# Gated convolution and linear scan, layer norms, ternary-weight feed-forward

A Trainium2 kernel in raw Bass, and a series of changes to it. Each change is traced through the code, then its result is given.

The kernel works on tiles of TT = 512 rows in a software pipeline: in each step `s`, `tiles(s)` gives tile `n` to the input stage, `c` to convolution, scan and gate, `fa` to the feed-forward part and `e` to the final norm and residual sum. Every engine has its own instruction list, and within a step much of the work of VectorE, ScalarE and GpSimd is sorted by a position number before it is issued. For each channel block, ScalarE's `centre_tap` fills one of two `vl` slots, VectorE adds the other taps and runs `scan` in place, ScalarE's `d_conv` and VectorE's `y` build `yb`, and GpSimd's `keep_state` saves the last column in `carry`. SP loads inputs, stores results and transposes blocks out of the slots of `tp`. Only counting semaphores order the engines against each other.

## The inputs

The reference program's inputs, by name, type and shape:

~~~text
L0_attn_x: float32 [1, 8192, 512]
L0_attn_in_proj_w: float32 [512, 1024]
L0_attn_in_proj_b: float32 [1024]
L0_attn_conv_w: float32 [512, 1, 3]
L0_attn_conv_b: float32 [512]
L0_attn_logit_a: float32 [512]
L0_attn_ssm_b: float32 [512]
L0_attn_ssm_c: float32 [512]
L0_attn_ssm_d: float32 [512]
L0_attn_out_proj_w: float32 [512, 512]
L0_attn_out_proj_b: float32 [512]
L0_attn_ln_w: float32 [512]
L0_attn_ln_b: float32 [512]
L0_ffn_W1: float32 [2048, 512]
L0_ffn_b1: float32 [2048]
L0_ffn_W2: float32 [512, 2048]
L0_ffn_b2: float32 [512]
~~~

## The kernel

This version passes the check below. Parts that the changes do not touch are left out, as marked.

~~~python
from contextlib import ExitStack
import concourse.bass as bass
from concourse import mybir
P = 128
D = 512
TT = 512
NB = TT // P
KC = D // P
LAG = 3
X_SLOTS = 4
G_SLOTS = 3
H_SLOTS = 4
T_SLOTS = 4
EPS = 1e-5
ACT_SCALE = 2048.0
F32 = mybir.dt.float32
F32R = mybir.dt.float32r
F16 = mybir.dt.float16
U32 = mybir.dt.uint32
ALU = mybir.AluOpType
ACT = mybir.ActivationFunctionType
AX = mybir.AxisListType
BIN, CW, CB, LA, SB, SC, SD, B1 = 0, 8, 20, 24, 28, 32, 36, 40
NPAR = 56
A_SLOTS = 2 * NB
W_SLOTS = NB
AT_F_ADD, AT_F_STATS, AT_F_AGGR = 0.0, 0.8, 1.15
AT_F_NORM = (3.15, 3.45, 4.4, 5.0)
AT_FINISH = (3.1, 3.5, 5.0, 5.1)
AT_PAIR = (2.2, 5.0)
AT_LN1 = 9.0
AT_NORMS, AT_NORMS_END = 7.7, 6.7
AT_T3_HI = (15.2, 15.6, 17.1, 17.3)
AT_T3_LO = (15.3, 15.7, 17.15, 17.35)
AT_T3_HI_END, AT_T3_LO_END = (14.15, 14.4, 15.3, 16.2), (14.17, 14.19, 15.4, 16.25)
AT_V = (8.9, 8.95, 16.3, 17.2)
AT_V_2 = (16.2, 16.3, 17.2, 17.3)
AT_FRONT_2, AT_T_LO_2 = (10.5, 11.5, 12.5, 13.5), (10.6, 11.6, 12.6, 13.6)
W_PAIRS, W_OUT, W_NORMS = 8, 12, 15
W_GPSIMD = (0, 1, 2, 3, 4, 5, 7, 13, *range(W_NORMS, 28, 2))
AT_W_PAIRS = (5.7, 6.5, 7.46, 7.48, 7.6, 7.7, 7.8, 7.9)
AT_SCALE_LAST = (10.3, 10.6, 11.3, 11.6)
AT_FRONT = (7.5, 7.6, 7.7, 7.8)
AT_T_LO = (7.55, 7.65, 7.75, 7.85)
ABS_AFTER_V = {(0, 0): range(0, 3), (0, 2): range(3, 6),
               (1, -1): range(6, 12), (1, 0): range(12, 14), (1, 1): range(14, 16)}
def at_w(i):
    if i < W_PAIRS:
        return AT_PAIR[0] + 1.5 + .45 * i
    if i < W_NORMS:
        return AT_NORMS + (-.1, 3.9, 6.9)[i - W_OUT]
    return .62 * (i - W_NORMS)
def run(items):
    for _, work in sorted(items, key=lambda item: item[0]):
        work()
def spread(at, step, works):
    return [(at + step * i, w) for i, w in enumerate(works)]
def build(nc, x, w_in, w_out, w1t, w2t, params, rows, out):
    T = x.shape[0]
    NT = T // TT
    FF = w1t.shape[1]
    FC = FF // P
    def half(n):
        return (9 if n is not None else 7) * FC // 16
    STEPS = range(-1, NT + 2)
# ... lines 66 to 71 left out
    NQ = FF // 512
    BQ = 512 // P
    chunks = [w1_d[i // KC, i % KC] for i in range(KC * NQ)] + [w2_d[c] for c in range(FC)]
    NCH = len(chunks)
    with ExitStack() as ctx:
        def sb(name, shape, dt=F32):
            return ctx.enter_context(nc.sbuf_tensor(name, shape, dt))
        def sem(name):
            return ctx.enter_context(nc.semaphore(name))
# ... lines 81 to 83 left out
        wo_lo = sb("wo_lo", [P, KC, D], F32R)
        w1 = sb("w1", [P, KC, FF], F16)
        w2 = sb("w2", [P, FC, D], F16)
        row = sb("row", [P, 4, D])
        ob_row, lnw_row, lnb_row, b2_row = (row[:, i, :] for i in range(4))
        ident = sb("ident", [P, P])
        par = sb("par", [P, NPAR])
        xs = sb("xs", [P, X_SLOTS, NB, D])
        xn = sb("xn", [P, D])
        tp = sb("tp", [P, T_SLOTS, 2, D], F16)
        hb = sb("hb", [P, NB, D])
        x1T = sb("x1T", [P, 2, 2 * KC, TT], F16)
        x3T = sb("x3T", [P, 2 * KC, TT], F16)
        vb = sb("vb", [P, 2 * KC * (TT + 2)])
        v = vb[:, :].rearrange("p (s k t) -> p s k t", s=2, k=KC)
        wf = vb[:, 0:KC * 2 * D].rearrange("p (k n) -> p k n", k=KC)
        vl = sb("vl", [P, 2, TT])
        yb = sb("yb", [P, KC, TT])
        g_hi = sb("g_hi", [P, KC, TT], F32R)
        g_lo = sb("g_lo", [P, KC, TT], F32R)
        gg = sb("gg", [P, G_SLOTS, TT])
        wch = xs[:, X_SLOTS - 2:, :, :].rearrange("p s j d -> p (s j) d")
        h_hi = sb("h_hi", [P, H_SLOTS, TT], F16)
        h_lo = sb("h_lo", [P, H_SLOTS, TT], F16)
        bn = sb("bn", [P, 5, NB, 6])
        mv = sb("mv", [P, 5, NB, 2])
        ve = sb("ve", [P, 5, NB])
        rs1 = sb("rs1", [P, 4, NB])
        nm1 = sb("nm1", [P, 4, NB])
        rsc = sb("rsc", [P, 3, NB])
        c0 = sb("c0", [P, 4, NB])
        rs4 = sb("rs4", [P, NB])
        nm4 = sb("nm4", [P, NB])
        mhalf = sb("mhalf", [P, NB])
        carry = sb("carry", [P, KC])
        tmp4 = sb("tmp4", [P, 3, NB])
        ones = sb("ones", [P, P])
# ... lines 121 to 124 left out
        bu_sig = sb("bu_sig", [P, KC])
        a_par = sb("a_par", [P, KC])
        cb_par = sb("cb_par", [P, KC])
        f_sc = sb("f_sc", [P, FC])
        f_inv = sb("f_inv", [P, FC])
# ... lines 130 to 132 left out
        misc = [ctx.enter_context(nc.psum_tensor(f"misc{i}", [P, 512], F32)) for i in range(2)]
        f1b = [ctx.enter_context(nc.psum_tensor(f"f1b{i}", [P, 512], F32)) for i in range(2)]
        f2b = [ctx.enter_context(nc.psum_tensor(f"f2b{i}", [P, 512], F32)) for i in range(NB)]
# ... lines 136 to 151 left out
        xn_ok, x1_hi, x1_lo, v_mm, v_ok = sem("xn_ok"), sem("x1_hi"), sem("x1_lo"), sem("v_mm"), sem("v_ok")
        transposed = [sem(f"transposed{i}") for i in range(T_SLOTS)]
        left_ok, right_ok = sem("left_ok"), sem("right_ok")
        tap1, tap0, tap2, scan_ok, carry_ok, dv_ok, y_ok, sy_ok, u_mm, g_ok, ghi_ok, glo_ok = (
            sem("tap1"), sem("tap0"), sem("tap2"), sem("scan_ok"), sem("carry_ok"), sem("dv_ok"),
            sem("y_ok"), sem("sy_ok"), sem("u_mm"), sem("g_ok"), sem("ghi_ok"), sem("glo_ok"))
        res_ok, resb_ok, o_mm, h_ok, a1_ok, a2_ok, x1_ok, n3_ok, x3_hi, x3_lo = (
            sem("res_ok"), sem("resb_ok"), sem("o_mm"), sem("h_ok"), sem("a1_ok"), sem("a2_ok"),
# ... lines 160 to 164 left out
        def tiles(s):
            return [t if 0 <= t < NT else None for t in (s - 2, s - 1, s + 1, s - 3)]
        groups = []
        for s in STEPS:
# ... lines 169 to 174 left out
            groups += us + os_ + vs
        misc_no = {g: i for i, g in enumerate(groups)}
        reader = {"u": g_ok, "v": v_ok, "o": h_ok}
        blocks = []
        for s in STEPS:
            _, c, n, _ = tiles(s)
            blocks += [("t1", n, j) for j in range(NB)] if n is not None else []
            blocks += [("t3", c, j) for j in range(NB)] if c is not None else []
        block_no = {b: i for i, b in enumerate(blocks)}
        def wait_transposed(eng, m):
            eng.wait_ge(transposed[m % T_SLOTS], 16 * (m // T_SLOTS + 1))
        def wait_tile(eng, kind, t):
            for j in range(NB - T_SLOTS, NB):
                wait_transposed(eng, block_no[kind, t, j])
        def bank(kind, t, i):
            if (kind, t) == ("u", 0):
                return f2b[i]
            return misc[misc_no[kind, t, i] % 2]
        def x3T_of(t):
            return x1T[:, t % 2] if t == NT - 2 else x3T
        def mean_var(ln):
            return mv[:, ln, :, :]
        def raw_stats(ln):
            return bn[:, ln, :, :]
        def sum_slot(i):
            return i % A_SLOTS, 16 * (i // A_SLOTS + 1)
        def conv_slot(i):
            return A_SLOTS - W_SLOTS + i % W_SLOTS, 16 * (NCH // A_SLOTS + i // W_SLOTS + 1)
        def chunk_dst(i):
            return w1[:, i % KC, (i // KC) * 512:(i // KC + 1) * 512] if i < NCH // 2 else w2[:, i - NCH // 2, :]
        def first_no(i):
            return len([q for q in range(i + 1) if (q in W_GPSIMD) == (i in W_GPSIMD)])
        def first_summand(eng, i, done):
            m, (slot, loaded) = i // (NCH // 2), conv_slot(i)
            eng.wait_ge(chunk_in[slot], loaded)
            eng.tensor_scalar(chunk_dst(i), wch[:, slot, :], thr[:, 2 + m:3 + m], 1.0,
                              ALU.is_ge, ALU.subtract).then_inc(done, 1)
        block = ctx.enter_context(nc.Block())
        @block.sync
        def _(sp):
# ... lines 215 to 223 left out
            def load_to_sum(i):
                if i >= A_SLOTS:
                    sp.wait_ge(abs_ok[i % 2], (i - A_SLOTS) // 2 + 1)
                slot, _ = sum_slot(i)
                sp.dma_start(wch[:, slot, :], chunks[i]).then_inc(chunk_in[slot], 16)
            def load_to_convert(i):
                if i < W_SLOTS:
                    sp.wait_ge(abs_ok[i % 2], (NCH - W_SLOTS + i) // 2 + 1)
                else:
                    sp.wait_ge(w_ok, i - W_SLOTS + 1)
                slot, _ = conv_slot(i)
                sp.dma_start(wch[:, slot, :], chunks[i]).then_inc(chunk_in[slot], 16)
            def store(t, j):
                if t < NT - 1:
                    sp.wait_ge(fin_ok, NB * t + j + 1)
                else:
                    sp.wait_ge(fin_last, j + 1)
                sp.dma_start(out_d[t, j], hb[:, j, :]).then_inc(out_st[j], 16)
            def transpose(kind, t, j):
                if kind == "t1":
                    dst, split = x1T[:, t % 2], x1_lo
                    if t > 1 and j == 0:
                        sp.wait_ge(u_mm, KC * (t - 1))
                else:
                    dst, split = x3T_of(t), x3_lo
                    if t == NT - 2 and j == 0:
                        sp.wait_ge(u_mm, KC * (t + 1))
                    elif t > 0 and j == 0:
                        sp.wait_ge(f1_mm, FC * min(t, NT - 2))
                r = block_no[kind, t, j] % T_SLOTS
                sp.wait_ge(split, NB * t + j + 1)
                sp.dma_start_transpose(dst[:, :, j * P:(j + 1) * P],
                                       tp[:, r].rearrange("p h d -> p (h d)")).then_inc(transposed[r], 16)
            def transposes(kind, t):
                for j in range(NB):
                    transpose(kind, t, j)
# ... lines 260 to 270 left out
            sp.dma_start(yb[:, :, :], w_out_d).then_inc(wout_in, 16)
            for j, part in enumerate((range(8, 12), range(12, 14), range(14, 16), range(16, NCH))):
                transpose("t1", 1, j)
                for i in part:
# ... lines 275 to 279 left out
            for i in range(W_SLOTS, 2 * W_SLOTS):
                load_to_convert(i)
            for j, i in enumerate(range(2 * W_SLOTS, 2 * W_SLOTS + NB)):
                transpose("t1", 2, j)
                load_to_convert(i)
# ... lines 285 to 306 left out
        def _(pe):
            def take(kind, t, i):
                m = misc_no[kind, t, i]
                if m >= 2:
                    k, t0, i0 = groups[m - 2]
                    pe.wait_ge(reader[k], 4 * t0 + i0 + 1)
                return bank(kind, t, i)
# ... lines 314 to 355 left out
            def f2(t, j):
                i = FC * t + j
                if j == 0 and t > 0:
                    pe.wait_ge(f_ok, NB * t)
                pe.wait_ge(hl_ok, i + 1)
# ... lines 361 to 367 left out
            def setup_in_proj():
                pe.wait_ge(pmx, KC + 1)
                pe.transpose(f2b[0][0:1, 0:P], wmax[:, 5:6], ident[:, :]).then_inc(pm1, 1)
                pe.wait_ge(pmx, KC + 2)
                pe.matmul(f2b[1][:, 0:1], ones[0:1, :], wrow[0:1, 0:1], start=True, stop=True).then_inc(pm1, 1)
# ... lines 373 to 420 left out
        def _(ve_):
            chain = [0]
            def link(ins):
                ins.then_inc(prep, 1)
                chain[0] += 1
                ve_.wait_ge(prep, chain[0])
            def stats(ln, t, j, src):
                if t > 0:
                    ve_.wait_ge(mv_ok[ln], NB * (t - 1) + j + 1)
                ve_.bn_stats(raw_stats(ln)[:, j, :], src).then_inc(bn_ok[ln], 1)
            def aggr(ln, t, j):
                ve_.wait_ge(bn_ok[ln], NB * t + j + 1)
                if t > 0:
                    ve_.wait_ge(rs_ok[ln], t)
                ve_.bn_aggr(mean_var(ln)[:, j, :], raw_stats(ln)[:, j, :]).then_inc(mv_ok[ln], 1)
            def lo(t, j):
                i = FC * t + j
                ve_.wait_ge(hh_ok, i + 1)
                ve_.scalar_tensor_tensor(out=h_lo[:, i % H_SLOTS, :], in0=gg[:, i % G_SLOTS, :],
                                         scalar=f_sc[:, j:j + 1], in1=h_hi[:, i % H_SLOTS, :],
                                         op0=ALU.mult, op1=ALU.subtract).then_inc(hl_ok, 1)
            def f_add(e, j):
                if e == NT - 1:
                    ve_.wait_ge(f2_sum, j + 1)
                elif j == 0:
                    ve_.wait_ge(f2_mm, FC * (e + 1))
                if e + 1 < NT:
                    ve_.wait_ge(x3_lo, NB * (e + 1) + j + 1)
                else:
                    ve_.wait_ge(out_st[j], 16 * e)
                ve_.tensor_tensor(hb[:, j, :], f2b[j][:, :], b2_row, ALU.add).then_inc(f_ok, 1)
            def f_stats(e, j):
                ve_.wait_ge(f_ok, NB * e + j + 1)
                stats(4, e, j, hb[:, j, :])
            def epilogue(e):
                return (spread(AT_F_ADD, .2, [lambda j=j: f_add(e, j) for j in range(NB)])
                        + spread(AT_F_STATS, .1, [lambda j=j: f_stats(e, j) for j in range(NB)])
                        + spread(AT_F_AGGR, .01, [lambda j=j: aggr(4, e, j) for j in range(NB)]))
            def ln1(n, at=AT_LN1):
                def st(j):
                    if n == 0:
                        ve_.wait_ge(x0_in[j], 16)
                    elif j == 0:
                        ve_.wait_ge(x_in[n % X_SLOTS], 16 * (n // X_SLOTS + (1 if n % X_SLOTS else 0)))
                    stats(0, n, j, xs[:, n % X_SLOTS, j, :])
                return (spread(at, .01, [lambda j=j: st(j) for j in range(NB)])
                        + spread(at + .04, .001, [lambda j=j: aggr(0, n, j) for j in range(NB)]))
            def conv_scan(c):
                def taps(b, first):
                    i = KC * c + b
                    if first:
                        ve_.wait_ge(tap1, i + 1)
                        if b == 0:
                            ve_.wait_ge(left_ok, c + 1)
                            ve_.wait_ge(right_ok, c + 1)
                        src, w, done = v[:, c % 2, b, 0:TT], par[:, CW + b:CW + b + 1], tap0
                    else:
                        ve_.wait_ge(tap0, i + 1)
                        src, w, done = v[:, c % 2, b, 2:TT + 2], par[:, CW + 8 + b:CW + 9 + b], tap2
                    dst = vl[:, i % 2, :]
                    ve_.scalar_tensor_tensor(out=dst, in0=src, scalar=w, in1=dst,
                                             op0=ALU.mult, op1=ALU.add).then_inc(done, 1)
                def scan(b):
                    i = KC * c + b
                    ve_.wait_ge(tap2, i + 1)
                    ve_.wait_ge(dv_ok, i + 1)
                    if c > 0:
                        ve_.wait_ge(carry_ok, i - KC + 1)
                    ve_.tensor_tensor_scan(out=vl[:, i % 2, :], data0=a_par[:, b:b + 1].to_broadcast([P, TT]),
                                           data1=vl[:, i % 2, :],
                                           initial=carry[:, b:b + 1] if c > 0 else 0.0,
                                           op0=ALU.mult, op1=ALU.add).then_inc(scan_ok, 1)
                def y(b):
                    i = KC * c + b
                    ve_.wait_ge(scan_ok, i + 1)
                    ve_.wait_ge(dv_ok, i + 1)
                    dst = yb[:, b, :]
                    ve_.scalar_tensor_tensor(out=dst, in0=vl[:, i % 2, :], scalar=cb_par[:, b:b + 1], in1=dst,
                                             op0=ALU.mult, op1=ALU.add).then_inc(y_ok, 1)
                items = []
                for b, at in zip(range(0, KC, 2), AT_PAIR):
                    items += spread(at, .2, [lambda b=b: taps(b, True), lambda b=b: taps(b + 1, True),
                                             lambda b=b: taps(b, False), lambda b=b: taps(b + 1, False)])
                    items += spread(at + .9, .4, [lambda b=b: scan(b), lambda b=b: scan(b + 1)])
                    items += spread(at + 1.8, .2, [lambda b=b: y(b), lambda b=b: y(b + 1)])
                return items
            def gate(c, b):
                i = KC * c + b
                ve_.wait_ge(sy_ok, i + 1)
                ve_.wait_ge(u_mm, i + 1)
                dst = yb[:, b, :]
                ve_.scalar_tensor_tensor(out=dst, in0=bank("u", c, b)[:, :], scalar=bu_sig[:, b:b + 1], in1=dst,
                                         op0=ALU.add, op1=ALU.mult).then_inc(g_ok, 1)
            def gate_lo(c, b):
                ve_.wait_ge(ghi_ok, KC * c + b + 1)
                ve_.tensor_tensor(g_lo[:, b, :], yb[:, b, :], g_hi[:, b, :].bitcast(F32),
                                  ALU.subtract).then_inc(glo_ok, 1)
            def t_lo(kind, t, j):
                src, ok, done = (xn[:, :], x1_hi, x1_lo) if kind == "t1" else (hb[:, j, :], x3_hi, x3_lo)
                r = block_no[kind, t, j] % T_SLOTS
                ve_.wait_ge(ok, NB * t + j + 1)
                ve_.scalar_tensor_tensor(out=tp[:, r, 1, :], in0=src, scalar=ACT_SCALE, in1=tp[:, r, 0, :],
                                         op0=ALU.mult, op1=ALU.subtract).then_inc(done, 1)
            def h_add(c, j):
                ve_.wait_ge(o_mm, NB * c + j + 1)
                ve_.wait_ge(resb_ok, NB * c + j + 1)
                ve_.scalar_tensor_tensor(out=hb[:, j, :], in0=bank("o", c, j)[:, :], scalar=inv_sig[:, 0:1],
                                         in1=hb[:, j, :], op0=ALU.mult, op1=ALU.add).then_inc(h_ok, 1)
            def h_stats(c, j):
                ve_.wait_ge(h_ok, NB * c + j + 1)
                stats(1, c, j, hb[:, j, :])
            def norms(c):
                xsl = xs[:, c % X_SLOTS]
                def a1(j):
                    if j == 0:
                        ve_.wait_ge(rs_ok[1], c + 1)
                    ve_.scalar_tensor_tensor(out=hb[:, j, :], in0=hb[:, j, :], scalar=mean_var(1)[:, j, 0:1],
                                             in1=lnw_row, op0=ALU.subtract, op1=ALU.mult).then_inc(a1_ok, 1)
                def a2(j):
                    ve_.wait_ge(a1_ok, NB * c + j + 1)
                    ve_.scalar_tensor_tensor(out=hb[:, j, :], in0=hb[:, j, :], scalar=rsc[:, 0, j:j + 1],
                                             in1=lnb_row, op0=ALU.mult, op1=ALU.add).then_inc(a2_ok, 1)
                def b_stats(j):
                    ve_.wait_ge(a2_ok, NB * c + j + 1)
                    stats(2, c, j, hb[:, j, :])
                def x1(j):
                    if j == 0:
                        ve_.wait_ge(rs_ok[2], c + 1)
                    ve_.scalar_tensor_tensor(out=xsl[:, j, :], in0=hb[:, j, :], scalar=rsc[:, 1, j:j + 1],
                                             in1=xsl[:, j, :], op0=ALU.mult, op1=ALU.add).then_inc(x1_ok, 1)
                def c_stats(j):
                    ve_.wait_ge(x1_ok, NB * c + j + 1)
                    stats(3, c, j, xsl[:, j, :])
                def n3(j):
                    if j == 0:
                        ve_.wait_ge(rs_ok[3], c + 1)
                    ve_.tensor_scalar(hb[:, j, :], xsl[:, j, :], mean_var(3)[:, j, 0:1], rsc[:, 2, j:j + 1],
                                      ALU.subtract, ALU.mult).then_inc(n3_ok, 1)
                kinds = [a1, a2, b_stats, lambda j: aggr(2, c, j), x1, c_stats, lambda j: aggr(3, c, j), n3]
                return spread(AT_NORMS if c < NT - 2 else AT_NORMS_END, .25, [lambda f=f, j=j: f(j) for f in kinds for j in range(NB)])
            def setup_in_proj():
                for k in range(KC):
# ... lines 563 to 581 left out
            def setup_split(part):
                for i in part:
                    k, hs = i % KC, (D if i < KC else 0)
                    ve_.wait_ge(win_h, i + 1)
                    ve_.scalar_tensor_tensor(out=win_lo[:, k, hs:hs + D], in0=wf[:, k, hs:hs + D],
                                             scalar=wmax[:, 7:8], in1=win_hi[:, k, hs:hs + D],
                                             op0=ALU.mult, op1=ALU.subtract).then_inc(win_l, 1)
            def setup_params():
                ve_.wait_ge(par_in, 16)
                link(ve_.tensor_scalar(bu_sig[:, :], par[:, BIN:BIN + KC], sig[:, 0:1], None, ALU.mult))
                link(ve_.tensor_tensor(cb_par[:, :], par[:, SC:SC + KC], par[:, SB:SB + KC], ALU.mult))
                ve_.wait_ge(tanh_ok, 1)
                ve_.tensor_scalar(a_par[:, :], a_par[:, :], 1.0, 0.5, ALU.add, ALU.mult).then_inc(a_ok, 1)
                ve_.wait_ge(a_ok, 1)
                link(ve_.tensor_scalar(f_inv[:, :].bitcast(U32), par[:, B1:B1 + FC].bitcast(U32), 0x7FFFFFFF, None,
# ... lines 597 to 602 left out
            def setup_out_proj(k):
                ve_.wait_ge(wo_h, k + 1)
                ve_.tensor_tensor(wo_lo[:, k, :], yb[:, k, :], wo_hi[:, k, :].bitcast(F32),
                                  ALU.subtract).then_inc(wo_l, 1)
# ... lines 607 to 616 left out
            def abs_sum(i):
                slot, loaded = sum_slot(i)
                ve_.wait_ge(chunk_in[slot], loaded)
                ve_.tensor_reduce(asum[:, i:i + 1], wch[:, slot, :], AX.X, ALU.add,
                                  apply_absolute_value=True).then_inc(abs_ok[1], 1)
# ... lines 622 to 630 left out
            for s in STEPS:
                fa, c, n, e = tiles(s)
                items = []
                if e is not None:
                    items += epilogue(e)
                if n is not None and s > 2:
                    items += ln1(n)
                if c is not None:
                    items += conv_scan(c)
                if s == 1:
                    for b, at in zip(range(0, KC, 2), AT_PAIR):
                        items += spread(at + 2.1, .1, [lambda b=b: gate(c, b), lambda b=b: gate(c, b + 1),
                                                       lambda b=b: gate_lo(c, b), lambda b=b: gate_lo(c, b + 1)])
                    items += ln1(n, AT_PAIR[0] + .85)
                    items += [(at, lambda j=j: t_lo("t1", n, j)) for j, at in enumerate(AT_T_LO)]
                    items += [(AT_W_PAIRS[i], lambda i=i: ternary(i)) for i in range(W_PAIRS)]
                if fa is not None:
                    items += spread(1.2, 1, [lambda j=j: lo(fa, j) for j in range(half(n))])
                if s == 2:
                    items += [(at_w(i) + 1.2, lambda i=i: ternary(i)) for i in range(W_NORMS, NCH - NB)]
                run(items)
                front = n is not None and n > 3
                if c is not None and c > 0:
                    gate(c, 0)
                    gate(c, 1)
                if front:
                    t_lo("t1", n, 0)
                if c is not None and c > 0:
                    gate_lo(c, 0)
                    gate(c, 2)
                    gate_lo(c, 1)
                if front:
                    t_lo("t1", n, 1)
                if c is not None and c > 0:
                    gate(c, 3)
                    gate_lo(c, 2)
# ... lines 667 to 670 left out
                if s == -1:
                    setup_split(range(KC))
                    run(ln1(1))
                    setup_split(range(KC, 2 * KC))
                    for j, part in enumerate(((), (1, 3), (5, 7), (9, 11))):
                        for i in part:
                            abs_sum(i)
# ... lines 678 to 688 left out
                if c is not None:
                    for j in range(NB):
# ... lines 691 to 693 left out
                        if j:
                            h_stats(c, j - 1)
                            if j > 1:
                                aggr(1, c, j - 2)
                    h_stats(c, NB - 1)
                    aggr(1, c, NB - 2)
                    aggr(1, c, NB - 1)
                    items = norms(c)
                if s == 2:
                    items += ln1(n, 9.9)
                    items += [(at, lambda j=j: t_lo("t1", n, j)) for j, at in enumerate(AT_T_LO_2)]
                if s == 1:
                    items += [(at_w(i), lambda i=i: ternary(i)) for i in range(W_OUT, W_NORMS)]
                if fa is not None:
                    items += spread(half(n) + (.2 if s == 2 or n is None else 1.2), 1,
                                    [lambda j=j: lo(fa, j) for j in range(half(n), FC)])
                if c is not None:
                    items += [(at, lambda j=j: t_lo("t3", c, j)) for j, at in enumerate(AT_T3_LO if n is not None else AT_T3_LO_END)]
                run(items)
            e = NT - 1
            for j in range(NB + 1):
                if j < NB:
                    f_add(e, j)
                    f_stats(e, j)
                    aggr(4, e, j)
                if j:
                    ve_.wait_ge(fn_ok, NB * e + j)
# ... lines 721 to 723 left out
        def _(act):
# ... lines 725 to 735 left out
                    act.wait_ge(f2_mm, i - H_SLOTS + 1)
                else:
                    act.wait_ge(abs_ok[0], NCH // 2)
                act.activation(h_hi[:, i % H_SLOTS, :], gg[:, i % G_SLOTS, :], ACT.Copy,
                               scale=f_sc[:, j:j + 1]).then_inc(hh_ok, 1)
            def ffn(t, js):
                return (spread(js[0], 1, [lambda j=j: gelu(t, j) for j in js])
                        + spread(js[0] + 1.1, 1, [lambda j=j: hi(t, j) for j in js]))
            def ffn_norm(e, j):
                if j == 0:
                    act.wait_ge(rs_ok[4], e + 1)
                act.activation(hb[:, j, :], hb[:, j, :], ACT.Identity, bias=nm4[:, j:j + 1],
                               scale=rs4[:, j:j + 1]).then_inc(fn_ok, 1)
            def centre_tap(c, b):
                i = KC * c + b
                act.wait_ge(v_ok, i + 1)
                if i >= 2:
                    act.wait_ge(y_ok, i - 1)
                    act.wait_ge(carry_ok, i - 1)
                act.activation(vl[:, i % 2, :], v[:, c % 2, b, 1:TT + 1], ACT.Identity,
                               bias=par[:, CB + b:CB + b + 1], scale=par[:, CW + 4 + b:CW + 5 + b]).then_inc(tap1, 1)
            def d_conv(c, b):
                i = KC * c + b
                act.wait_ge(tap2, i + 1)
                if c > 0:
                    act.wait_ge(glo_ok, i - KC + 1)
                elif b == 0:
                    act.wait_ge(wo_l, KC)
                act.activation(yb[:, b, :], vl[:, i % 2, :], ACT.Copy,
                               scale=par[:, SD + b:SD + b + 1]).then_inc(dv_ok, 1)
            def residual(c, j):
                if c > 0:
                    act.wait_ge(x3_lo, NB * (c - 1) + j + 1)
                if c > 1:
                    act.wait_ge(out_st[j], 16 * (c - 1))
                act.activation(hb[:, j, :], xs[:, c % X_SLOTS, j, :], ACT.Identity, bias=nm1[:, c % 4, j:j + 1],
                               scale=rs1[:, c % 4, j:j + 1]).then_inc(res_ok, 1)
            def silu_y(c, b):
                act.wait_ge(y_ok, KC * c + b + 1)
                act.activation(yb[:, b, :], yb[:, b, :], ACT.Silu).then_inc(sy_ok, 1)
            def gate_hi(c, b):
                act.wait_ge(g_ok, KC * c + b + 1)
                if b == 0 and c > 0:
                    act.wait_ge(o_mm, NB * c)
                act.activation(g_hi[:, b, :], yb[:, b, :], ACT.Copy).then_inc(ghi_ok, 1)
# ... lines 781 to 788 left out
            def t_hi(kind, t, j):
                src, ok, done = (xn[:, :], xn_ok, x1_hi) if kind == "t1" else (hb[:, j, :], n3_ok, x3_hi)
                m = block_no[kind, t, j]
                act.wait_ge(ok, NB * t + j + 1)
                if m >= T_SLOTS:
                    wait_transposed(act, m - T_SLOTS)
                act.activation(tp[:, m % T_SLOTS, 0, :], src, ACT.Copy, scale=ACT_SCALE).then_inc(done, 1)
            def front(n, j):
                norm_x(n, j)
                t_hi("t1", n, j)
            def silu_v(n, b):
                act.wait_ge(v_mm, KC * n + b + 1)
                if n > 1 and b == 0:
                    act.wait_ge(tap2, KC * (n - 1))
                if n == 0 and b == 0:
                    act.wait_ge(win_l, 2 * KC)
                if n > 0 and b == 0:
                    act.wait_ge(left_ok, n)
                    if n > 1:
                        act.wait_ge(right_ok, n - 1)
                act.activation(v[:, n % 2, b, 1:TT + 1], bank("v", n, b)[:, :], ACT.Silu,
                               bias=par[:, BIN + KC + b:BIN + KC + b + 1], scale=inv_sig[:, 0:1]).then_inc(v_ok, 1)
            def abs_sum(i):
# ... lines 812 to 814 left out
                if n >= H_SLOTS:
                    act.wait_ge(abs_ok[0], n - H_SLOTS + 1)
                act.activation(h_hi[:, n % H_SLOTS, :], wch[:, slot, :], ACT.Abs,
                               accum_out=asum[:, i:i + 1]).then_inc(abs_ok[0], 1)
            def scale_w2(j):
                act.wait_ge(w_ok, NCH // 2 + j + 1)
                act.activation(w2[:, j, :], w2[:, j, :], ACT.Copy, scale=f_inv[:, j:j + 1]).then_inc(w2_ok, 1)
            act.wait_ge(par_in, 16)
            act.activation(a_par[:, :], par[:, LA:LA + KC], ACT.Tanh, scale=0.5).then_inc(tanh_ok, 1)
            for s in STEPS:
                fa, c, n, e = tiles(s)
                items = []
                if e is not None:
                    items += [(at, lambda j=j: ffn_norm(e, j)) for j, at in enumerate(AT_F_NORM)]
                if c is not None:
                    for b, at in zip(range(0, KC, 2), AT_PAIR):
                        items += spread(at - .3, .15, [lambda b=b: centre_tap(c, b), lambda b=b: centre_tap(c, b + 1)])
                        items += spread(at + .85, .05, [lambda b=b: d_conv(c, b), lambda b=b: d_conv(c, b + 1)])
                if fa is not None:
                    items += ffn(fa, range(half(n)))
                if s == 1:
                    for b, at in zip(range(0, KC, 2), AT_PAIR):
                        items += spread(at + 2.05, .1, [lambda b=b: silu_y(c, b), lambda b=b: silu_y(c, b + 1),
                                                        lambda b=b: gate_hi(c, b), lambda b=b: gate_hi(c, b + 1)])
                    items += spread(AT_PAIR[0] + .9, .01, [lambda j=j: residual(c, j) for j in range(NB)])
                    items += [(at, lambda j=j: front(n, j)) for j, at in enumerate(AT_FRONT)]
                    items += [(AT_PAIR[1] + at, lambda b=b: silu_v(n, b)) for b, at in enumerate((3.0, 3.01, 3.02, 3.03))]
                    run(items)
                    items = [lambda j=j: t_hi("t3", c, j) for j in range(NB)]
                    for f in items:
                        f()
                    continue
                if s == 2:
                    items += [(at_w(i) + 2.1, lambda i=i: scale_w2(i - NCH // 2)) for i in range(NCH // 2, NCH - NB)]
                run(items)
                if c is not None and c > 0:
                    for b in range(KC):
                        silu_y(c, b)
                works = [[], [], [], []]
                if c is not None and c > 0:
                    works = [[lambda: gate_hi(c, 0), lambda: gate_hi(c, 1)],
                             [lambda: gate_hi(c, 2), lambda: residual(c, 0), lambda: gate_hi(c, 3)],
                             [lambda: residual(c, 1), lambda: residual(c, 2)], [lambda: residual(c, 3)]]
                if s == 2:
                    works = [[], [], [], sum(works, [])]
                for j in range(NB):
                    if n is not None and n not in (1, 3):
                        front(n, j)
                    for work in works[j]:
                        work()
                if s == -1:
                    act.wait_ge(prep, 2)
                    for i in range(2 * KC):
                        k, hs = i % KC, (D if i < KC else 0)
                        act.activation(win_hi[:, k, hs:hs + D], wf[:, k, hs:hs + D], ACT.Copy,
                                       scale=wmax[:, 7:8]).then_inc(win_h, 1)
                if s == 0:
                    act.wait_ge(wout_in, 16)
                    for k in range(KC):
                        act.activation(wo_hi[:, k, :], yb[:, k, :], ACT.Copy).then_inc(wo_h, 1)
                for i in ABS_AFTER_V.get((n, -1), ()):
                    abs_sum(2 * i)
                items = ffn(fa, range(half(n), FC)) if fa is not None else []
                if s == 2:
                    items += [(at, lambda j=j: front(n, j)) for j, at in enumerate(AT_FRONT_2)]
                    items += [(at, lambda j=j: scale_w2(j)) for j, at in enumerate(AT_SCALE_LAST, FC - NB)]
                if n is not None:
                    for b, at in enumerate(AT_V if s != 2 else AT_V_2):
                        if s == -1:
                            items.append((at, lambda j=b: front(1, j)))
                        items.append((at, lambda b=b: silu_v(n, b)))
                        items += [(at, lambda i=i: abs_sum(2 * i)) for i in ABS_AFTER_V.get((n, b), ())]
                if c is not None:
                    items += [(at, lambda j=j: t_hi("t3", c, j))
                              for j, at in enumerate(AT_T3_HI if n is not None else AT_T3_HI_END)]
                run(items)
            for j in range(NB):
# ... lines 892 to 894 left out
        def _(pool):
            chain = [0]
            def link(ins):
                ins.then_inc(pool_ok, 1)
                chain[0] += 1
                pool.wait_ge(pool_ok, chain[0])
            def rstd(ln, t, dst, last, js=slice(0, NB)):
                pool.wait_ge(mv_ok[ln], NB * t + js.stop)
                link(pool.tensor_scalar(ve[:, ln, js], mean_var(ln)[:, js, 1], EPS, None, ALU.add))
                ins = pool.tensor_tensor(dst, ve[:, ln, js], mhalf[:, js], ALU.pow)
                if last:
                    ins.then_inc(rs_ok[ln], 1)
                else:
                    link(ins)
            def rstd_x(n):
                if n > 3:
                    pool.wait_ge(res_ok, NB * (n - 3))
                rstd(0, n, rs1[:, n % 4, :], False)
                link(pool.tensor_tensor(tmp4[:, 0, :], mean_var(0)[:, :, 0], rs1[:, n % 4, :], ALU.mult))
                pool.tensor_scalar(nm1[:, n % 4, :], tmp4[:, 0, :], -1.0, None, ALU.mult).then_inc(rs_ok[0], 1)
            def rstd_b(c):
                rstd(2, c, rsc[:, 1, :], False)
                pool.tensor_tensor(c0[:, c % 4, :], mean_var(2)[:, :, 0], rsc[:, 1, :], ALU.mult).then_inc(rs_ok[2], 1)
            def rstd_f(e, js=slice(0, NB)):
                if e > 0:
                    pool.wait_ge(fn_ok, NB * e)
                rstd(4, e, rs4[:, js], False, js)
                link(pool.tensor_tensor(tmp4[:, 1, js], mean_var(4)[:, js, 0], rs4[:, js], ALU.mult))
                link(pool.tensor_tensor(tmp4[:, 2, js], tmp4[:, 1, js], c0[:, e % 4, js], ALU.add))
                pool.tensor_scalar(nm4[:, js], tmp4[:, 2, js], -1.0, None, ALU.mult).then_inc(rs_ok[4], 1)
            def finish(e, j):
                pool.wait_ge(fn_ok, NB * e + j + 1)
                pool.tensor_tensor(hb[:, j, :], hb[:, j, :], xs[:, e % X_SLOTS, j, :], ALU.add).then_inc(fin_ok, 1)
            def keep_state(c, b):
                i = KC * c + b
                pool.wait_ge(scan_ok, i + 1)
                pool.tensor_copy(carry[:, b:b + 1], vl[:, i % 2, TT - 1:TT]).then_inc(carry_ok, 1)
            def add_bias(c, j):
                pool.wait_ge(res_ok, NB * c + j + 1)
                pool.tensor_tensor(hb[:, j, :], hb[:, j, :], ob_row, ALU.add).then_inc(resb_ok, 1)
            def edges(n):
                if n < NT:
                    pool.wait_ge(v_ok, KC * (n + 1))
                if n == 0:
                    pool.memset(v[:, 0, :, 0:1], 0.0).then_inc(left_ok, 1)
                    return
                if n < NT:
                    if n > 1:
                        pool.wait_ge(tap2, KC * (n - 1))
                    pool.tensor_copy(v[:, n % 2, :, 0:1], v[:, (n - 1) % 2, :, TT:TT + 1]).then_inc(left_ok, 1)
                    pool.tensor_copy(v[:, (n - 1) % 2, :, TT + 1:TT + 2], v[:, n % 2, :, 1:2]).then_inc(right_ok, 1)
                else:
                    pool.memset(v[:, (n - 1) % 2, :, TT + 1:TT + 2], 0.0).then_inc(right_ok, 1)
            pool.memset(ident[:, :], 0.0).then_inc(const_ok, 1)
            pool.memset(ones[:, :], 1.0).then_inc(const_ok, 1)
            pool.wait_ge(const_ok, 2)
            pool.affine_select(out=ident[:, :], in_=ident[:, :], compare_op=ALU.not_equal, fill=1.0, base=0,
                               pattern=[[-1, P]], channel_multiplier=1).then_inc(const_ok, 1)
            link(pool.memset(mhalf[:, :], -0.5))
            for s in STEPS:
                fa, c, n, e = tiles(s)
                items = []
                if e is not None:
                    rstd_f(e)
                    items += [(at, lambda j=j: finish(e, j)) for j, at in enumerate(AT_FINISH)]
                if c is not None:
                    for b, at in zip(range(0, KC, 2), AT_PAIR):
                        items += spread(at + 1.0, .4, [lambda b=b: keep_state(c, b), lambda b=b: keep_state(c, b + 1)])
                if s == 1:
                    items.append((AT_PAIR[0] + 1.0, lambda: rstd_x(n)))
                    items.append((at_w(0) - .01, lambda: pool.wait_ge(thr_ok, 2)))
                    items += [(at_w(i), lambda i=i: first_summand(pool, i, tp_ok)) for i in range(W_PAIRS) if i in W_GPSIMD]
                if s == 2:
                    items += [(at_w(i), lambda i=i: first_summand(pool, i, tp_ok)) for i in range(W_NORMS, NCH) if i in W_GPSIMD]
                run(items)
                if n is not None and s > 2:
                    rstd_x(n)
                if s < 0:
                    rstd_x(0)
                    rstd_x(1)
                if c == 0:
                    pool.wait_ge(row_in, 16)
# ... lines 977 to 999 left out
def kernel(**inputs):
# ... lines 1001 to 1003 left out
    def get(name):
        return np.asarray(inputs[name])
# ... lines 1006 to 1021 left out
    args = [nc.dram_tensor(n, a.shape, mybir.dt.from_np(a.dtype), kind="ExternalInput").ap() for n, a in arrays.items()]
    out = nc.dram_tensor("out_dram", arrays["x_dram"].shape, F32, kind="ExternalOutput").ap()
# ... lines 1024 to 1027 left out
~~~

## The check

Each version is built for the chip and then run in the instruction-level simulator with its race detector on. The run must end, and the outputs must be finite and agree with the reference within bounds. A version can fail by a data race (a PSUM bank conflict among them), a semaphore race, a deadlock, NaN or inf, wrong values, a read of memory that it has not written, or a refusal by the build. The simulator fills memory that was never written with NaN and refuses most reads of bytes that still belong to an earlier tile.

## Change 1, to the kernel above

~~~diff
--- before.py
+++ after.py
@@ -25,8 +25,7 @@
 A_SLOTS = 2 * NB
 W_SLOTS = NB
 AT_F_ADD, AT_F_STATS, AT_F_AGGR = 0.0, 0.8, 1.15
-AT_F_NORM = (3.15, 3.45, 4.4, 5.0)
-AT_FINISH = (3.1, 3.5, 5.0, 5.1)
+AT_F_NORM = (2.7, 3.3, 4.4, 5.0)
 AT_PAIR = (2.2, 5.0)
 AT_LN1 = 9.0
 AT_NORMS, AT_NORMS_END = 7.7, 6.7
@@ -829,7 +828,7 @@
                 if c is not None:
                     for b, at in zip(range(0, KC, 2), AT_PAIR):
                         items += spread(at - .3, .15, [lambda b=b: centre_tap(c, b), lambda b=b: centre_tap(c, b + 1)])
-                        items += spread(at + .85, .05, [lambda b=b: d_conv(c, b), lambda b=b: d_conv(c, b + 1)])
+                        items += spread(at + 1.2, .4, [lambda b=b: d_conv(c, b), lambda b=b: d_conv(c, b + 1)])
                 if fa is not None:
                     items += ffn(fa, range(half(n)))
                 if s == 1:
@@ -953,10 +952,11 @@
             link(pool.memset(mhalf[:, :], -0.5))
             for s in STEPS:
                 fa, c, n, e = tiles(s)
-                items = []
                 if e is not None:
                     rstd_f(e)
-                    items += [(at, lambda j=j: finish(e, j)) for j, at in enumerate(AT_FINISH)]
+                    for j in range(NB):
+                        finish(e, j)
+                items = []
                 if c is not None:
                     for b, at in zip(range(0, KC, 2), AT_PAIR):
                         items += spread(at + 1.0, .4, [lambda b=b: keep_state(c, b), lambda b=b: keep_state(c, b + 1)])
~~~

This change moves the first two `ffn_norm` positions earlier and the `d_conv` positions later on ScalarE, and makes GpSimd issue all four `finish` calls ahead of `keep_state`. Two things are to be checked: whether `scan` still gets `dv_ok` without a circular wait through `lo`, and whether every `fn_ok` count that `finish` needs can arrive without `centre_tap` first needing `carry_ok` from a later `keep_state`.

`scan` for blocks 0 and 1 sits at 3.1 and 3.5 on VectorE, behind `lo(fa, 0)` at 1.2 and `lo(fa, 1)` at 2.2. ScalarE's `d_conv` sits at 3.4 and 3.8, behind `hi` for block 2 at 3.1, which for fa > 0 asks `f2_mm` for FC * fa - 1, a count of the previous tile. For the second pair, `hi` for block 5 at 6.1 asks for FC * fa + 2, which rests on `lo(fa, 1)`. So `dv_ok` arrives.

In step 3, e = 0 and c = 2. GpSimd issues `finish(0, 0)` to `finish(0, 3)`, then `keep_state(2, 0)`. `finish(0, 3)` waits for `fn_ok` 4, whose last increment is `ffn_norm(0, 3)` at 5.0 on ScalarE. Ahead of it stands `centre_tap(2, 2)` at 4.7 with i = 10, waiting for `carry_ok` 9. Two tiles gave 8; the ninth is `keep_state(2, 0)`, behind `finish(0, 3)`.

The Trainium skill (PSUM — Partial Sum Buffer) states that both queues are strict FIFO, so the circle closes and the kernel deadlocks.

Verdict: it deadlocks.

Result: the version deadlocked.

~~~text
DeadlockException: Deadlock detected!
simulate(): machine quiescent with 51 timeline(s) still parked — deadlock:
  core 0 I-13282: parked on SemWait { wait: SyncWait { sync_type: semaphore, id: 177, ant_name: Some("carry_ok"), wait_mode: sem_ge_imm, wait_value: Some(9), wait_reg: None }, receive_overhead_ns: 8 }
  core 0 I-13285: parked on DeviceAcquire { device: Engine { engine: Activation, component: WAIT_STAGE }, role: OTHER, parts: DeviceParts { mask: 65535, mode: 0 } }
  core 0 I-1535: parked on DeviceAcquire { device: Engine { engine: PE, component: WAIT_STAGE }, role: OTHER, parts: DeviceParts { mask: 65535, mode: 0 } }
  core 0 I-1535: parked on SemWait { wait: SyncWait { sync_type: semaphore, id: 198, ant_name: Some("gelu_ok"), wait_mode: sem_ge_imm, wait_value: Some(22), wait_reg: None }, receive_overhead_ns: 29 }
[cut]
~~~

## Change 2, to the kernel above

~~~diff
--- before.py
+++ after.py
@@ -750,8 +750,8 @@
                 i = KC * c + b
                 act.wait_ge(v_ok, i + 1)
                 if i >= 2:
-                    act.wait_ge(y_ok, i - 1)
-                    act.wait_ge(carry_ok, i - 1)
+                    act.wait_ge(scan_ok, i - 1)
+                    act.wait_ge(dv_ok, i - 1)
                 act.activation(vl[:, i % 2, :], v[:, c % 2, b, 1:TT + 1], ACT.Identity,
                                bias=par[:, CB + b:CB + b + 1], scale=par[:, CW + 4 + b:CW + 5 + b]).then_inc(tap1, 1)
             def d_conv(c, b):
~~~

This change makes `centre_tap` wait on `scan_ok` and `dv_ok` of the channel block two earlier, in place of `y_ok` and `carry_ok`. Two things are to be checked: whether the new `scan_ok` and `dv_ok` counts are reached by instructions that do not depend on the waiting `centre_tap`, and whether every reader of `vl[:, i % 2, :]`, `y` and `keep_state` included, is done before `centre_tap` overwrites it.

For `centre_tap(0, 2)` in step 1, i = 2, so both new waits ask for a count of 1. `d_conv(0, 0)` sits at 3.05 on ScalarE, ahead of 4.7. `scan(0)` at 3.1 on VectorE needs `tap2` and `dv_ok` of block 0, which go back to `centre_tap(0, 0)` at 1.9. Neither needs the waiting instruction, so the counts arrive.

Slot 0 of `vl` holds the scan result, and `y(0)` and `keep_state(0, 0)` read it. In step 1 `silu_y(0, 0)` at 4.25 waits for `y_ok` 1 on ScalarE, so `y(0)` is done before 4.7. `keep_state(0, 0)` on GpSimd waits for `scan_ok` 1, copies column 511 and raises `carry_ok`, the count no longer waited for. `scan` asks for `carry_ok` only when c > 0. Copy and overwrite both start from `scan_ok` 1 with nothing between them: a data race on `vl`, and `carry` can take a centre-tap value.

From step 2, `silu_y` follows `run(items)`, so `y` loses its order too; step 1 meets the GpSimd reader first.

Verdict: it fails with a data race.

Result: the version failed with a data race.

~~~text
RaceCondition: Single-core race (core 0)
WRITE(vl) without proper synchronization with prior op READ(vl) which is Pool instruction #21, but this WRITE is only synchronized with Pool instructions through #20.
Prior Instruction I-16140 :  PL TensorCopy wait:S[scan_ok]>=1 out=[dt.float32@carry_set:[[4, 128], [1, 1]]] in=[dt.float32@vl_set+511:[[1024, 128], [1, 1]]]  update:S[carry_ok]++1
Current Instruction I-12951 : ACT Activation wait:S[dv_ok]>=1 out=[dt.float32@vl_set:[[1024, 128], [1, 512]]] in=[dt.float32@vb_set+1029:[[4112, 128], [1, 512]], dt.float32@par_set+22:[[56, 128], [1, 1]], dt.float32@par_set+14:[[56, 128], [1, 1]], 0] func=ActivationFunctionType.Identity  update:S[tap1]++1
~~~

## Change 3, to the kernel above

~~~diff
--- before.py
+++ after.py
@@ -838,6 +838,7 @@
                                                         lambda b=b: gate_hi(c, b), lambda b=b: gate_hi(c, b + 1)])
                     items += spread(AT_PAIR[0] + .9, .01, [lambda j=j: residual(c, j) for j in range(NB)])
                     items += [(at, lambda j=j: front(n, j)) for j, at in enumerate(AT_FRONT)]
+                    items += [(AT_PAIR[1] + 2.9, lambda b=b: centre_tap(1, b)) for b in range(KC)]
                     items += [(AT_PAIR[1] + at, lambda b=b: silu_v(n, b)) for b, at in enumerate((3.0, 3.01, 3.02, 3.03))]
                     run(items)
                     items = [lambda j=j: t_hi("t3", c, j) for j in range(NB)]
@@ -850,18 +851,14 @@
                 if c is not None and c > 0:
                     for b in range(KC):
                         silu_y(c, b)
-                works = [[], [], [], []]
                 if c is not None and c > 0:
-                    works = [[lambda: gate_hi(c, 0), lambda: gate_hi(c, 1)],
-                             [lambda: gate_hi(c, 2), lambda: residual(c, 0), lambda: gate_hi(c, 3)],
-                             [lambda: residual(c, 1), lambda: residual(c, 2)], [lambda: residual(c, 3)]]
-                if s == 2:
-                    works = [[], [], [], sum(works, [])]
+                    for b in range(KC):
+                        gate_hi(c, b)
                 for j in range(NB):
                     if n is not None and n not in (1, 3):
                         front(n, j)
-                    for work in works[j]:
-                        work()
+                    if c is not None and c > 0:
+                        residual(c, j)
                 if s == -1:
                     act.wait_ge(prep, 2)
                     for i in range(2 * KC):
~~~

This change adds `centre_tap(1, b)` for all `b` to step 1 on ScalarE, and issues all `gate_hi` calls before the `front` and `residual` loop. Two things are to be checked: whether each added `centre_tap` can get its `y_ok` and `carry_ok` counts there and keeps `tap1` in step, and whether `gate_hi` before `front` agrees with VectorE's order of `gate` and `t_lo`.

The added `centre_tap(1, b)` sit at 7.9 in step 1, where c = 0. For b = 0 and 1, i is 4 and 5, and the waits ask for `y_ok` and `carry_ok` 3 and 4, which tile 0 supplies. For b = 2, i = 6 and the wait is `y_ok` 5. Tile 0 gives four increments; the fifth is `y(0)` of tile 1, which waits for `dv_ok` 5. That count comes from `d_conv(1, 0)`, issued by ScalarE in step 2, behind the parked `centre_tap(1, 2)`. ScalarE's queue is strict FIFO (the Trainium skill, PSUM — Partial Sum Buffer), so the engine waits for its own later instruction: a deadlock.

Step 2 would also issue `centre_tap(1, b)` again and put `tap1` four ahead of its blocks, but the queue never gets there.

The second place is faulty as well when n > 3. VectorE puts `t_lo("t1", n, 0)` before `gate(c, 2)`, while ScalarE puts `gate_hi(c, 2)` before `front(n, 0)`; each waits for the other. That needs step 3 or later, so step 1 stops first.

Verdict: it deadlocks.

Result: the version deadlocked.

~~~text
DeadlockException: Deadlock detected!
simulate(): machine quiescent with 52 timeline(s) still parked — deadlock:
  core 0 I-12999: parked on SemWait { wait: SyncWait { sync_type: semaphore, id: 179, ant_name: Some("y_ok"), wait_mode: sem_ge_imm, wait_value: Some(5), wait_reg: None }, receive_overhead_ns: 4 }
  core 0 I-16208: parked on SemWait { wait: SyncWait { sync_type: semaphore, id: 166, ant_name: Some("v_ok"), wait_mode: sem_ge_imm, wait_value: Some(12), wait_reg: None }, receive_overhead_ns: 8 }
  core 0 I-187: parked on SemWait { wait: SyncWait { sync_type: semaphore, id: 194, ant_name: Some("x3_lo"), wait_mode: sem_ge_imm, wait_value: Some(1), wait_reg: None }, receive_overhead_ns: 0 }
[cut]
~~~

## Change 4, to the kernel above

~~~diff
--- before.py
+++ after.py
@@ -25,7 +25,7 @@
 A_SLOTS = 2 * NB
 W_SLOTS = NB
 AT_F_ADD, AT_F_STATS, AT_F_AGGR = 0.0, 0.8, 1.15
-AT_F_NORM = (3.15, 3.45, 4.4, 5.0)
+AT_F_NORM = (2.7, 3.3, 4.4, 5.0)
 AT_FINISH = (3.1, 3.5, 5.0, 5.1)
 AT_PAIR = (2.2, 5.0)
 AT_LN1 = 9.0
@@ -829,7 +829,7 @@
                 if c is not None:
                     for b, at in zip(range(0, KC, 2), AT_PAIR):
                         items += spread(at - .3, .15, [lambda b=b: centre_tap(c, b), lambda b=b: centre_tap(c, b + 1)])
-                        items += spread(at + .85, .05, [lambda b=b: d_conv(c, b), lambda b=b: d_conv(c, b + 1)])
+                        items += spread(at + 1.2, .4, [lambda b=b: d_conv(c, b), lambda b=b: d_conv(c, b + 1)])
                 if fa is not None:
                     items += ffn(fa, range(half(n)))
                 if s == 1:
~~~

This change moves the first two `ffn_norm` positions earlier and the `d_conv` positions later in ScalarE's order. Two things are to be checked: whether nothing ScalarE issues before `d_conv` waits on VectorE work queued behind the `scan` that needs `dv_ok`, and whether the new place of `ffn_norm` among `centre_tap`, `finish` and `keep_state` leaves `rs_ok[4]`, `fn_ok` and `carry_ok` without a circular wait.

`d_conv` sits at 3.4, 3.8, 6.2 and 6.6 on ScalarE, `scan` at 3.1, 3.5, 5.9 and 6.3 on VectorE. Before 3.4, `hi` for block 2 asks `f2_mm` for FC * fa - 1, the previous tile, when fa > 0; for tile 0 it asks `abs_ok[0]`, which ScalarE itself raised in earlier steps. In step 1 `residual` at 3.1 to 3.13 has no wait, since c = 0. Before 6.2, `hi` for block 5 asks for FC * fa + 2, resting on `lo(fa, 1)` at 2.2, and `gelu` for block 6 reuses the `gg` slot of `lo(fa, 3)` at 4.2. In step 2 each `scale_w2` in the same list as `d_conv` sits 0.9 after its `ternary`: 3.34 against 2.44. `centre_tap` at 4.7 and 4.85 needs `y` at 4.0 and 4.2. Each partner precedes the scan concerned.

`ffn_norm(e, 0)` at 2.7 needs `rs_ok[4]`, from `rstd_f(e)` after the `aggr` calls at 1.15 to 1.18. GpSimd's order is `finish` 3.1, `keep_state` 3.2, `finish` 3.5, `keep_state` 3.6, `finish` 5.0 and 5.1. The first two need `ffn_norm` at 2.7 and 3.3. The last needs 5.0, behind `centre_tap` asking `carry_ok` KC * c + 1 and + 2, which the copies at 3.2 and 3.6 supply. No circle forms.

Verdict: it passes the check.

Result: the version passed the check.
